# A change to a kernel

A Trainium2 kernel in raw Bass. Each change is traced through the code before it is run; then its result is given, and at the end why.

## The inputs

From the reference program:

~~~python
kernel_name = 'mk_seq_postln_d1_jaxref_r4_864b27'
_drawn_inputs = setup_inputs
def setup_inputs(seed: int=0):
    np.random.seed(seed)
    _w = jnp.asarray
    def _L0_attn_setup():
        import jax, jax.numpy as jnp
        import numpy as np
        B, L, DM = (4, 512, 256)
        key = jax.random.key(seed)
        ks = jax.random.split(key, 13)
        n = lambda k, shape, s=1.0: jax.random.normal(k, shape, dtype=jnp.float32) * s
        W_SCALE = 0.02
        K_SCALE = 0.02
        return {'u': n(ks[0], (B, L, DM)), 'Wq': n(ks[1], (DM, DM), W_SCALE), 'bq': n(ks[2], (DM,), W_SCALE), 'Wk': n(ks[3], (DM, DM), W_SCALE), 'bk': n(ks[4], (DM,), W_SCALE), 'Wv': n(ks[5], (DM, DM), W_SCALE), 'bv': n(ks[6], (DM,), W_SCALE), 'k_kernel': n(ks[7], (DM, L), K_SCALE), 'k_D': n(ks[8], (DM,)), 'ssm_kernel': n(ks[9], (DM, L), K_SCALE), 'D': n(ks[10], (DM,)), 'Wo': n(ks[11], (DM, DM), W_SCALE), 'bo': n(ks[12], (DM,), W_SCALE)}
    _L0_attn_in = _L0_attn_setup()
    def _L0_ffn_setup():
        import jax, jax.numpy as jnp
        import numpy as np
        import math
        BETA = 0.9
        THRESHOLD = 1.0
        NUM_STEPS = 5
        ALPHA = 2.0
        @jax.custom_vjp
        def spike_fn(u):
            return (u > 0).astype(u.dtype)
        def _spike_fwd(u):
            return (spike_fn(u), u)
        def _spike_bwd(u, g):
            s = jnp.pi / 2.0 * ALPHA * u
            return (g * (ALPHA / 2.0) / (1.0 + s * s),)
        spike_fn.defvjp(_spike_fwd, _spike_bwd)
        key = jax.random.key(seed)
        k1, k2, k3 = jax.random.split(key, 3)
        n_embd = 256
        x = jax.random.normal(k1, (4, 512, n_embd), dtype=jnp.float32)
        W_fc = jax.random.normal(k2, (4 * n_embd, n_embd), dtype=jnp.float32) / math.sqrt(n_embd)
        W_proj = jax.random.normal(k3, (n_embd, 4 * n_embd), dtype=jnp.float32) / math.sqrt(4 * n_embd)
        return {'x': x, 'W_fc': W_fc, 'W_proj': W_proj}
    _L0_ffn_in = _L0_ffn_setup()
    _d = {'L0_attn_u': _L0_attn_in['u'], 'L0_attn_Wq': _L0_attn_in['Wq'], 'L0_attn_bq': _L0_attn_in['bq'], 'L0_attn_Wk': _L0_attn_in['Wk'], 'L0_attn_bk': _L0_attn_in['bk'], 'L0_attn_Wv': _L0_attn_in['Wv'], 'L0_attn_bv': _L0_attn_in['bv'], 'L0_attn_k_kernel': _L0_attn_in['k_kernel'], 'L0_attn_k_D': _L0_attn_in['k_D'], 'L0_attn_ssm_kernel': _L0_attn_in['ssm_kernel'], 'L0_attn_D': _L0_attn_in['D'], 'L0_attn_Wo': _L0_attn_in['Wo'], 'L0_attn_bo': _L0_attn_in['bo'], 'L0_ffn_W_fc': _L0_ffn_in['W_fc'], 'L0_ffn_W_proj': _L0_ffn_in['W_proj']}
    _x0 = _d['L0_attn_u']
    _d['L0_attn_u'] = jax.random.normal(jax.random.fold_in(jax.random.key(seed), 1), (16, 512, 256), dtype=_x0.dtype)
    del _x0
    return _d
def setup_inputs(seed=0):
    import zlib
    import numpy as np
    out = dict(_drawn_inputs(seed))
    spreads = {}
    factors = {'L0_attn_bq': 8.0,
     'L0_attn_bk': 8.0,
     'L0_attn_bv': 8.0,
     'L0_attn_k_kernel': 5.25,
     'L0_attn_k_D': 2.704,
     'L0_attn_ssm_kernel': 5.227}
    for name, (base, spread) in spreads.items():
        noise = np.random.default_rng([zlib.crc32(name.encode()), seed]).standard_normal(out[name].shape)
        drawn = base * np.exp(spread * noise) if base else spread * noise
        out[name] = jnp.asarray(drawn.astype(out[name].dtype))
    for name, factor in factors.items():
        out[name] = (out[name] * factor).astype(out[name].dtype)
    return out
~~~

## The kernel

This version passes the check below. Parts that the changes do not touch are left out, as marked.

~~~python
from contextlib import ExitStack
import concourse.bass as bass
from concourse import mybir
ALU = mybir.AluOpType
ACT = mybir.ActivationFunctionType
F32 = mybir.dt.float32
F16 = mybir.dt.float16
BF16 = mybir.dt.bfloat16
I32 = mybir.dt.int32
AX = mybir.AxisListType
P = 128
B, L, D, F = 16, 512, 256, 1024
NI = L // P
DT = D // P
FT = F // P
TOK = B * L
COL = NI * B
CH = 32
NC = D // CH
G = 8
GPC = CH // G
NG = D // G
HG = G // 2
HP = P // 2
ROWS = P + D * 2 * L
NU = 8
UP = TOK // NU
EPS = 1e-5
X1S = 2.0 ** 10
cW, cK1, cK2, cF, cP, cH, cLK, cLV, cBK, cBV, cL1 = range(11)
NST = 11
def spike_thresholds():
    import numpy as np
    one, beta = np.float32(1.0), np.float32(0.9)
    def spikes(bits):
        y = np.array(bits, np.int32).view(np.float32)
        mem, n = np.float32(0.0), 0
        for _ in range(5):
            reset = one if mem > one else np.float32(0.0)
            mem = np.float32(np.float32(np.float32(beta * mem) + y) - reset)
            n += bool(mem > one)
        return n
    found = []
    for n in range(1, 6):
        low, high = 0, int(np.array(4.0, np.float32).view(np.int32))
        while high - low > 1:
            mid = (low + high) // 2
            if spikes(mid) >= n:
                high = mid
            else:
                low = mid
        found.append(float(np.array(low, np.int32).view(np.float32)))
    return found
def build(nc, uT, u, wcat, wk_n, wv_n, bias, bo, k1, k2, kd1, kd2, woT, wfT, wpT, out):
    theta = spike_thresholds()
    STAIRS = 2 * len(theta)
    w16_dram = nc.dram_tensor("w16_dram", [P, NC, 2, DT * 3 * CH], F16, kind="Internal").ap()
    kpad_dram = nc.dram_tensor("kpad_dram", [2, 2, ROWS], F16, kind="Internal").ap()
    with ExitStack() as ctx:
        def sb(name, shape, dt):
            return ctx.enter_context(nc.sbuf_tensor(name, shape, dt))
        def sem(name):
            return ctx.enter_context(nc.semaphore(name))
        qy = sb("qy", [P, D * COL], F32)
        ident = sb("ident", [P, P], F32)
        st = sb("st", [P, 16], F32)
        gm = sb("gm", [P, 16], F32)
        um = sb("um", [P, NU + 2], F32)
        gu = sb("gu", [P, 1], F32)
        m2 = sb("m2", [P, 4], F32)
        s1 = sb("s1", [P, 6], F32)
        i1 = sb("i1", [P, 6], F32)
        s2 = sb("s2", [P, 3], F32)
        i2 = sb("i2", [P, 3], F32)
        srh = sb("srh", [P, 1], F32)
        tmp1 = sb("tmp1", [P, 16], F32)
        al = sb("al", [P, 8], F32)
        th = sb("th", [P, 8], F32)
        cell = sb("cell", [P, 2], F32)
        eps = sb("eps", [P, NI], F32)
        half_neg = sb("half_neg", [P, NI], F32)
        KB = 256
        arena = sb("arena", [P, 628 * KB // 4], F32)
        at = [0]
        def part(kb, shape, dt, pattern=None, **dims):
            a = arena[:, int(at[0]):int(at[0] + kb * KB)]
            at[0] += kb * KB
            if dt != F32:
                a = a.bitcast(dt)
            return a.rearrange(pattern, **dims) if pattern else a
# ... lines 91 to 100 left out
        T = part(6 * 8, None, F16, "p (k c a n) -> p k c a n", k=6, c=HG, a=2)
# ... lines 102 to 108 left out
        w_st = part(6, None, F32, "p (c x) -> p c x", c=NC)
        wn_st = part(4, None, F32, "p (c t n) -> p c t n", c=2, t=DT)
        kd_st = part(0.25, None, F32)[:, 0:2 * DT].rearrange("p (c t) -> p c t", c=2)
        at[0] = 0
        wf16 = part(8, None, F16, "p (a t n) -> p a t n", a=2, t=DT)
        wp16 = part(8, None, F16, "p (a t n) -> p a t n", a=2, t=FT)
        wo = part(2, None, F32, "p (t n) -> p t n", t=DT)
        bo_b = part(1, None, F32)
        stage_at = at[0]
        wf_st = part(8, None, F32, "p (t n) -> p t n", t=DT)
        wp_st = part(8, None, F32, "p (t n) -> p t n", t=FT)
        at[0] = stage_at
        hh = part(8, None, F32, "p (r n) -> p r n", r=4)
        h16 = part(16, None, F16, "p (a f n) -> p a f n", a=2, f=FT)
        yT = part(4, None, F32, "p (t n) -> p t n", t=DT)
        rb = part(4, None, F32, "p (i n) -> p i n", i=NI)
        ub = part(8, None, F32, "p (r i n) -> p r i n", r=2, i=NI)
        yst = part(8, None, F32, "p (r i n) -> p r i n", r=2, i=NI)
        x1 = part(8, None, F32, "p (r i n) -> p r i n", r=2, i=NI)
        x16 = part(8, None, F16, "p (r a t n) -> p r a t n", r=2, a=2, t=DT)
        rl = part(16, None, F32, "p (r n) -> p r n", r=FT)
# ... lines 130 to 137 left out
        ps = ctx.enter_context(nc.psum_tensor("ps", [P, 8, 512], F32))
        PA = ps[:, 0:4, :]
        PAS = (PA, ps[:, 4:8, :])
        PC1 = ps[:, 4:6, :]
        PC2 = ps[:, 6:8, :]
        PT = ps[:, 0:2, :]
        PW = ps[:, 2:4, :]
        PH = ps[:, 4:6, :]
        PD = ps[:, 6:8, :]
# ... lines 147 to 152 left out
        vlink = sem("vlink")
        scales1, scale_u, scales2 = sem("scales1"), sem("scale_u"), sem("scales2")
# ... lines 155 to 161 left out
        c1_half, c2_half = sem("c1_half"), sem("c2_half")
        w16_out = sem("w16_out")
        ld_wcur = [sem(f"ld_wcur{r}") for r in range(2)]
        proj, proj_read = sem("proj"), sem("proj_read")
        ktmp_ready, k_hi, k_lo = sem("ktmp_ready"), sem("k_hi"), sem("k_lo")
        kv_ready, kv_hi, kv_lo = sem("kv_ready"), sem("kv_hi"), sem("kv_lo")
        y_ready = sem("y_ready")
        ld_wo = sem("ld_wo")
        ld_t = [sem(f"ld_t{n}") for n in range(2)]
        ub_ready, yst_ready = sem("ub_ready"), sem("yst_ready")
        y_turned, yT_ready, wo_done, r_ready = sem("y_turned"), sem("yT_ready"), sem("wo_done"), sem("r_ready")
        ve_ready = [sem(f"ve_ready{n}") for n in range(2)]
        rs_ready, nm_ready, x1_ready = sem("rs_ready"), sem("nm_ready"), sem("x1_ready")
        rs2_ready, nm2_ready, ob_ready = sem("rs2_ready"), sem("nm2_ready"), sem("ob_ready")
        x_turned, x_hi, x_lo = sem("x_turned"), sem("x_hi"), sem("x_lo")
        up_done, rl_ready, hh_ready = sem("up_done"), sem("rl_ready"), sem("hh_ready")
        h_hi, h_lo = sem("h_hi"), sem("h_lo")
        down_done, stair, x2_ready = sem("down_done"), sem("stair"), sem("x2_ready")
        sum_ready, sum2_ready = sem("sum_ready"), sem("sum2_ready")
        moments = [sem(f"moments{n}") for n in range(2)]
        st2_done, gm2_done, scales3 = sem("st2_done"), sem("gm2_done"), sem("scales3")
        stored = [sem(f"stored{n}") for n in range(2)]
        block = ctx.enter_context(nc.Block())
        GC = G * COL
        HC = HG * COL
        ust = qy[:, :].rearrange("p (t n) -> p t n", t=DT)
        ysrc = qy[:, :].rearrange("p (d i b) -> p i d b", d=D, i=NI)
        def quarter_of(a, quarter):
            return a.rearrange("p (d i b) -> p b i d", d=CH, i=NI)[:, 4 * quarter:4 * quarter + 4]
        def dense(a):
            return a.rearrange("p (b i d) -> p b i d", b=4, i=NI)
        def group_of(s):
            return (s % GPC) * GC
        def windows_of(conv, s, half, last=False):
            if conv == 0:
                return T[:, s % 2 * 2 + half]
            return T2[:, half] if last and s >= GPC and s % 2 == 0 else T[:, 4 + half]
        def shifted(windows):
            t = windows.rearrange("p c a n -> p (c a) n")
            return t[HP:P, :, HP:L], t[0:HP, :, 0:L - HP]
        PAIR = 2 * GPC
        def phase1(eng, step):
            with eng.Fori(0, NC // 2 - 1) as pair:
                for s in range(PAIR):
                    step(s, pair * PAIR, True)
            last = (NC // 2 - 1) * PAIR
            for s in range(PAIR):
                step(s, last, s < GPC)
        @block.sync
        def _(sp):
# ... lines 212 to 219 left out
            def load_windows(conv, half, g):
                row = HG * 2 * L
                first = kpad_dram[conv, 0, P + (2 * g + half) * row:]
                second_place = conv == 1 and g >= NG - GPC and g % 2 == 0
                slot = 6 + half if second_place else 4 + half if conv else g % 2 * 2 + half
                windows = windows_of(conv, g % PAIR, half, g >= NG - PAIR)
                sp.dma_start(windows[0:HP].rearrange("p c a n -> p (c a n)"),
                             bass.AP(first.tensor, first.offset, [[ROWS - HP // 2, 2], [-1, HP // 2], [1, row]])
                             ).then_inc(t_in[slot], 16)
            def load_w(chunk, r):
                sp.dma_start(wcur[:, r].rearrange("p a t x -> p (a t x)"),
                             w16_dram[:, bass.ds(chunk, 1)].rearrange("p c a x -> p (c a x)")
                             ).then_inc(ld_wcur[r], 16)
# ... lines 233 to 239 left out
            def load_windows2(g):
                for half in range(2):
                    before = g - 1 if g <= NG - GPC else g - 2
                    if g != NG - GPC:
                        sp.wait_ge(c2_half, 2 * before + half + 1)
                    load_windows(1, half, g)
            for s in range(NG):
# ... lines 247 to 250 left out
                if s == NG - GPC:
                    sp.wait_ge(c1_half, 2 * s)
                if s >= NG - GPC:
                    load_windows2(s)
                if s + 2 < NG:
                    for half in range(2):
                        sp.wait_ge(c1_half, 2 * s + half + 1)
                        load_windows(0, half, s + 2)
                if 0 < s < NG - GPC:
                    load_windows2(s)
                if s == NG - GPC - 1:
                    sp.wait_ge(proj, GPC * NC)
                if s == NG - 3:
                    sp.dma_start(wf_st, wfT.rearrange("(t p) n -> p t n", p=P)).then_inc(ld_wf, 16)
                if s == NG - 2:
                    sp.dma_start(wp_st, wpT.rearrange("(t p) n -> p t n", p=P)).then_inc(ld_wp, 16)
            sp.dma_start(wo, woT.rearrange("(t p) n -> p t n", p=P)).then_inc(ld_wo, 16)
            sp.dma_start(bo_b[:, 0:D], bo.partition_broadcast(P)).then_inc(ld_wo, 16)
            sp.wait_ge(c2_half, 2 * (NG - 1))
            def load_u(b, r):
                sp.dma_start(ub[:, r], u[bass.ds(b * NI, NI)].rearrange("i p n -> p i n")).then_inc(ld_t[r], 16)
            def store(b, r):
                sp.wait_ge(ob_ready, b + 1)
                sp.dma_start(out[bass.ds(b * NI, NI)].rearrange("i p n -> p i n"), ob[:, r]).then_inc(stored[r], 16)
            load_u(0, 0)
            load_u(1, 1)
            with sp.Fori(0, B // 2 - 1) as pair:
                for r in range(2):
                    b = pair * 2 + r
                    sp.wait_ge(r_ready, b + 1)
                    load_u(b + 2, r)
                    store(b, r)
# ... lines 283 to 287 left out
        def _(act):
# ... lines 289 to 318 left out
            def k_part(quarter, r, n):
                act.wait_ge(ktmp_ready, n + 1)
                nc.scalar.activation(quarter_of(k16[:, r, 0], quarter), dense(ktmp[:, quarter % 2]), ACT.Copy
                                     ).then_inc(k_hi, 1)
            def copy_windows(s, g, half):
                act.wait_ge(c1_masked, 2 * g + half + 1)
                nc.scalar.activation(*shifted(windows_of(0, s, half)), ACT.Copy).then_inc(c1_copied, 1)
            def step(s, base, more):
                if not (isinstance(base, int) and base + s == NG - 1):
                    copy_windows(s + 1, base + s + 1, 0)
                    if not (isinstance(base, int) and base + s + 1 >= NG - GPC):
                        copy_windows(s + 1, base + s + 1, 1)
                if more:
                    k_part(s % GPC, (s // GPC + 1) % 2, base + s + GPC)
                act.wait_ge(kv_ready, base + s + 1)
                nc.scalar.activation(kv16[:, s % 2, 0], vbuf[:, s // GPC, group_of(s):group_of(s) + GC], ACT.Copy
                                     ).then_inc(kv_hi, 1)
# ... lines 336 to 342 left out
                for s in range(PAIR):
                    step(s, pair * PAIR, True)
            for s in range(PAIR):
                step(s, NG - PAIR, s < GPC)
            def y_turn(i):
                act.wait_ge(y_turned, i + 1)
                nc.scalar.activation(yT, PT, ACT.Copy).then_inc(yT_ready, 1)
            def norm(half, i, r):
                src, dst = (rb, x1[:, r]) if half == 0 else (x2, ob[:, r])
                act.wait_ge((nm_ready, nm2_ready)[half], i + 1)
                for j in range(NI):
                    last = nc.scalar.activation(dst[:, j], src[:, j], ACT.Identity, bias=nm[:, half, j:j + 1],
                                                scale=rs[:, half, j:j + 1])
                last.then_inc((x1_ready, ob_ready)[half], 1)
            def x_turn(i, r):
                act.wait_ge(x_turned, i + 1)
                nc.scalar.activation(x16[:, r, 0], PT, ACT.Copy, scale=X1S).then_inc(x_hi, 1)
            def hidden_relu(i, f):
                act.wait_ge(up_done, i * FT + f + 1)
                if not isinstance(i, int) or i >= 1:
                    act.wait_ge(hh_ready, i * FT + f - FT + 1)
                nc.scalar.activation(rl[:, f], PH[:, f % 2], ACT.Relu, scale=al[:, 4:5]).then_inc(rl_ready, 1)
            def hidden_hi(i, f):
                act.wait_ge(hh_ready, i * FT + f + 1)
                nc.scalar.activation(h16[:, 0, f], hh[:, f % 4], ACT.Copy).then_inc(h_hi, 1)
            def body(i, r, first, last):
                if not first and not last:
                    y_turn(i + 1)
                if not first:
                    act.wait_ge(down_done, i * 2)
                for f in range(FT + 4):
                    if f < FT:
                        hidden_relu(i, f)
                    if f >= 4:
                        hidden_hi(i, f - 4)
                if not first:
                    act_store_wait(i, r)
                    norm(1, i - 1, 1 - r)
                if not last:
                    norm(0, i + 1, 1 - r)
                    x_turn(i + 1, 1 - r)
            def act_store_wait(i, r):
                if isinstance(i, int):
                    if i >= 3:
                        act.wait_ge(stored[1 - r], 16 * ((i - 1) // 2))
                elif r == 0:
                    act.wait_ge(stored[1], (i // 2 if False else stored_turn[0]) * 16)
                else:
                    act.wait_ge(stored[0], stored_turn[1] * 16)
            stored_turn = [0, 0]
            act.wait_ge(y_ready, NG)
            nc.scalar.activation(yst[:, 0], ysrc[:, :, :, 0], ACT.Copy).then_inc(yst_ready, 1)
            y_turn(0)
            act.wait_ge(scales3, 1)
            nc.scalar.activation(wf16[:, 0], wf_st, ACT.Copy, scale=s1[:, cF:cF + 1]).then_inc(f_hi, 1)
            nc.scalar.activation(wp16[:, 0], wp_st, ACT.Copy, scale=s1[:, cP:cP + 1]).then_inc(f_hi, 1)
            y_turn(1)
            norm(0, 0, 0)
            x_turn(0, 0)
            body(0, 0, True, False)
# ... lines 403 to 413 left out
        def _(pool):
# ... lines 415 to 436 left out
            def k_part(quarter, r, n):
                pool.wait_ge(k_hi, n + 1)
                nc.gpsimd.tensor_tensor(quarter_of(k16[:, r, 1], quarter), dense(ktmp[:, quarter % 2]),
                                        quarter_of(k16[:, r, 0], quarter), ALU.subtract).then_inc(k_lo, 1)
            def step(s, base, more):
                if more:
                    k_part(s % GPC, (s // GPC + 1) % 2, base + s + GPC)
                pool.wait_ge(kv_hi, base + s + 1)
                nc.gpsimd.tensor_tensor(kv16[:, s % 2, 1], vbuf[:, s // GPC, group_of(s):group_of(s) + GC],
                                        kv16[:, s % 2, 0], ALU.subtract).then_inc(kv_lo, 1)
            for quarter in range(GPC):
                k_part(quarter, 0, quarter)
            phase1(pool, step)
            pool.wait_ge(st2_done, 1)
            nc.gpsimd.partition_all_reduce(gm[:, cF:cF + 3], st[:, cF:cF + 3], P, bass.bass_isa.ReduceOp.max
                                           ).then_inc(gm2_done, 1)
            def gather(i, r):
                if not isinstance(i, int):
                    pool.wait_ge(y_turned, i - 1)
                nc.gpsimd.tensor_copy(yst[:, r], ysrc[:, :, :, bass.ds(i, 1)].rearrange("p i d b -> p i (d b)")
                                      ).then_inc(yst_ready, 1)
            def add_bo(i, r, nth):
                pool.wait_ge(ld_t[r], 16 * nth)
                nc.gpsimd.tensor_tensor(ub[:, r], ub[:, r],
                                        bo_b[:, 0:D].unsqueeze(1).to_broadcast([P, NI, D]), ALU.add
                                        ).then_inc(ub_ready, 1)
            def h_part(i, f):
                pool.wait_ge(h_hi, i * FT + f + 1)
                nc.gpsimd.tensor_tensor(h16[:, 1, f], hh[:, f % 4], h16[:, 0, f], ALU.subtract).then_inc(h_lo, 1)
            def root(half, i):
                pool.wait_ge((r_ready, x2_ready)[half], i + 1)
                nc.gpsimd.tensor_tensor(ve[:, half], mv[:, half, :, 1], eps[:, :], ALU.add
                                        ).then_inc(ve_ready[half], 1)
                pool.wait_ge(ve_ready[half], i + 1)
                nc.gpsimd.tensor_tensor(rs[:, half], ve[:, half], half_neg[:, :], ALU.pow
                                        ).then_inc((rs_ready, rs2_ready)[half], 1)
# ... lines 473 to 479 left out
            def body(i, r, nth, left):
                for f in range(FT):
                    h_part(i, f)
                if left:
                    root(0, i + 1)
                if left > 1:
                    gather(i + 2, r)
                    add_bo(i + 2, r, nth)
                root(1, i)
# ... lines 489 to 494 left out
        def _(pe):
# ... lines 496 to 533 left out
            def conv1(s, g, k_ready):
                pe.wait_ge(k_lo, k_ready)
                if not isinstance(g, int) or g >= 2:
                    pe.wait_ge(kv_ready, g - 1)
                convolve(0, PC1[:, s % 2], lambda a, ch: k16[:, s // GPC, a,
                                                             group_of(s) + ch * COL:group_of(s) + (ch + 1) * COL],
                         s, g + 1, c1_half)
            def conv2(s, g):
                pe.wait_ge(kv_lo, g + 1)
                if not isinstance(g, int) or g >= 2:
                    pe.wait_ge(y_ready, g - 1)
                convolve(1, PC2[:, s % 2], lambda a, ch: kv16[:, s % 2, a, ch * COL:(ch + 1) * COL],
                         s, g + 1, c2_half, isinstance(g, int) and g >= NG - PAIR)
            def step(s, base, more, first=False):
                g = base + s
                if more:
                    if s % GPC == 0:
                        pe.wait_ge(ld_wcur[(s // GPC + 1) % 2], (chunk_reg[0] + s // GPC + 1) * 16)
                    project(s % GPC, (s // GPC + 1) % 2, g + GPC)
                conv1(s, g, base + (s // GPC + 1) * GPC)
                if not first:
                    conv2((s - 1) % PAIR, g - 1)
# ... lines 556 to 566 left out
            def turn(src, done):
                for i in range(NI):
                    for t in range(DT):
                        last = nc.tensor.transpose(PT[:, t, i * P:(i + 1) * P], src[:, i, t * P:(t + 1) * P],
                                                   ident[:, :])
                last.then_inc(done, 1)
            def turn_y(i, r):
                pe.wait_ge(yst_ready, i + 1)
                if not isinstance(i, int) or i >= 2:
                    pe.wait_ge(x_lo, i)
                    pe.wait_ge(x_hi, i)
                turn(yst[:, r], y_turned)
            def project_out(i):
                pe.wait_ge(yT_ready, i + 1)
                if not isinstance(i, int) or i >= 1:
                    pe.wait_ge(r_ready, i)
                for j in range(NI):
                    for t in range(DT):
                        last = nc.tensor.matmul(PW[:, j // 2, (j % 2) * D:(j % 2 + 1) * D], yT[:, t, j * P:(j + 1) * P],
                                                wo[:, t], start=(t == 0), stop=(t == DT - 1))
                last.then_inc(wo_done, 1)
            def turn_x(i, r):
                pe.wait_ge(x1_ready, i + 1)
                if isinstance(i, int) and i == 0:
                    pe.wait_ge(yT_ready, 2)
                turn(x1[:, r], x_turned)
            def up(i, r):
                pe.wait_ge(x_hi, i + 1)
                pe.wait_ge(x_lo, i + 1)
                for f in range(FT):
                    if not (isinstance(i, int) and i == 0 and f < 2):
                        pe.wait_ge(rl_ready, i * FT + f - 1)
                    k = 0
                    for t in range(DT):
                        for w, x in ((0, 0), (0, 1), (1, 0)):
                            last = nc.tensor.matmul(PH[:, f % 2], wf16[:, w, t, f * P:(f + 1) * P], x16[:, r, x, t],
                                                    start=(k == 0), stop=(k == 3 * DT - 1))
                            k += 1
                    last.then_inc(up_done, 1)
            def down_part(i, j, f, h, w, first, last):
                return nc.tensor.matmul(PD[:, j // 2, (j % 2) * D:(j % 2 + 1) * D],
                                        h16[:, h, f, j * P:(j + 1) * P], wp16[:, w, f], start=first, stop=last)
            def down_first(i):
                if not isinstance(i, int) or i >= 1:
                    pe.wait_ge(stair, i * STAIRS)
                for f in range(FT):
                    pe.wait_ge(h_hi, i * FT + f + 1)
                    for j in (0, 2):
                        for w in range(2):
                            down_part(i, j, f, 0, w, f == 0 and w == 0, False)
                for f in range(FT):
                    pe.wait_ge(h_lo, i * FT + f + 1)
                    for j in (0, 2):
                        down_part(i, j, f, 1, 0, False, f == FT - 1)
            def down(i, j):
                for f in range(FT):
                    for h, w in ((0, 0), (0, 1), (1, 0)):
                        last = down_part(i, j, f, h, w, f == 0 and (h, w) == (0, 0), f == FT - 1 and h == 1)
                last.then_inc(down_done, 1)
            def body(i, r, last):
                if not last and not (isinstance(i, int) and i == 0):
                    turn_y(i + 1, 1 - r)
                up(i, r)
                if not last:
                    project_out(i + 1)
                down_first(i)
                down(i, 1)
                if not last:
                    turn_x(i + 1, 1 - r)
                down(i, 3)
            pe.wait_ge(id_done, 1)
            turn_y(0, 0)
            pe.wait_ge(ld_wo, 32)
            project_out(0)
            turn_y(1, 1)
            turn_x(0, 0)
            pe.wait_ge(f_lo, 2)
            pe.wait_ge(f_hi, 2)
            body(0, 0, False)
            with pe.Fori(0, B // 2 - 1) as pair:
# ... lines 647 to 650 left out
        def _(dve):
            links = [0]
            def link(ins):
                links[0] += 1
                ins.then_inc(vlink, 1)
                dve.wait_ge(vlink, links[0])
            def pow2(dst, inv, src, tmp):
                link(nc.vector.tensor_scalar(tmp, src, 1e-12, None, ALU.max))
                link(nc.vector.tensor_scalar(tmp.bitcast(I32), tmp.bitcast(I32), 0x7F800000, None, ALU.bitwise_and))
                link(nc.vector.tensor_scalar(dst.bitcast(I32), tmp.bitcast(I32), -1.0, float(268 << 23),
                                             ALU.mult, ALU.add))
                link(nc.vector.tensor_scalar(inv.bitcast(I32), dst.bitcast(I32), -1.0, float(254 << 23),
                                             ALU.mult, ALU.add))
# ... lines 664 to 669 left out
            def max_abs(dst, src, axis=AX.XY):
                link(nc.vector.tensor_reduce(dst, src, axis, ALU.max, apply_absolute_value=True))
            def max_of_row_sums(col, src, n):
                link(nc.vector.tensor_reduce(tmp1[:, 0:n], src, AX.X, ALU.add, apply_absolute_value=True))
                max_abs(st[:, col:col + 1], tmp1[:, 0:n], AX.X)
# ... lines 675 to 682 left out
            for col, s in ((cBK, 0), (cBV, 1)):
                max_abs(st[:, col:col + 1], bias_b[:, :, s])
            dve.wait_ge(vlink, links[0])
            nc.vector.tensor_copy(st[:, NST:NST + 1], st[:, 0:1]).then_inc(st_done, 1)
            dve.wait_ge(gm_done, 1)
            pow2(s1[:, 0:3], i1[:, 0:3], gm[:, 0:3], tmp1[:, 0:3])
            nc.vector.memset(st[:, cF:cF + 3], 0.0).then_inc(scales1, 1)
            for n in range(NU):
                dve.wait_ge(ld_u[n], 16)
                max_abs(um[:, n:n + 1], ust[:, :, n * UP:(n + 1) * UP])
            nc.vector.tensor_reduce(um[:, NU:NU + 1], um[:, 0:NU], AX.X, ALU.max).then_inc(um_done, 1)
            dve.wait_ge(gu_done, 1)
            pow2(s2[:, 0:1], i2[:, 0:1], gu[:, :], tmp1[:, 0:1])
            nc.vector.memset(cell[:, 0:1], 0.0).then_inc(scale_u, 1)
            link(nc.vector.tensor_scalar(tmp1[:, 0:1], gu[:, :], gm[:, cLV:cLV + 1], gm[:, cBV:cBV + 1],
                                         ALU.mult, ALU.add))
# ... lines 699 to 714 left out
            def split_u(n):
                dve.wait_ge(u_hi, n + 1)
                cols = slice(n * UP, (n + 1) * UP)
                nc.vector.scalar_tensor_tensor(u16[:, 1, :, cols], ust[:, :, cols], s2[:, 0:1], u16[:, 0, :, cols],
                                               ALU.mult, ALU.subtract).then_inc(u_lo, 1)
# ... lines 720 to 730 left out
                        nc.vector.scalar_tensor_tensor(dst, src, al[:, 0:1], bb, ALU.mult, ALU.add
                                                       ).then_inc(ktmp_ready, 1)
                    else:
                        last = nc.vector.tensor_tensor(dst, src.rearrange("p (b i) d -> p b i d", i=NI),
                                                       bb.rearrange("p (b i) d -> p b i d", i=NI), ALU.add)
                last.then_inc(proj_read, 1)
            def final(g):
                return isinstance(g, int) and g >= NG - PAIR
            def mask(conv, s, g, half):
                if conv == 0:
                    dve.wait_ge(t_in[s % 2 * 2 + half], 8 * (g - s % 2) + 16)
                elif isinstance(g, int) and g >= NG - GPC:
                    nth = (g - (NG - GPC)) // 2 + 1
                    dve.wait_ge(t_in[4 + half] if g % 2 else t_in[6 + half],
                                16 * (NG - GPC + nth if g % 2 else nth))
                else:
                    dve.wait_ge(t_in[4 + half], 16 * (g + 1))
                tri = windows_of(conv, s, half, final(g))[0:HP].rearrange("p c a n -> p (c a) n")[:, :, 0:HP]
                nc.vector.tensor_tensor(tri, tri, causal[0:HP, 0:HP].unsqueeze(1).to_broadcast([HP, 2 * HG, HP]),
                                        ALU.mult).then_inc((c1_masked, c2_masked)[conv], 1)
            def windows1(s, g):
                for half in range(2):
                    mask(0, s, g, half)
                if isinstance(g, int) and g >= NG - GPC:
                    dve.wait_ge(c1_masked, 2 * g + 2)
                    nc.vector.tensor_copy(*shifted(windows_of(0, s, 1))).then_inc(c1_copied_v, 1)
            def windows2(s, g):
                for half in range(2):
                    mask(1, s, g, half)
                for half in range(2):
                    dve.wait_ge(c2_masked, 2 * g + half + 1)
                    nc.vector.tensor_copy(*shifted(windows_of(1, s, half, final(g)))).then_inc(c2_copied, 1)
# ... lines 763 to 774 left out
            def times_v(s, g, n):
                dve.wait_ge(c1_half, 2 * g + 2)
                dve.wait_ge(proj_read, n)
                v = vbuf[:, s // GPC, group_of(s):group_of(s) + GC]
                nc.vector.scalar_tensor_tensor(v, PC1[:, s % 2], al[:, 2:3], v, ALU.mult, ALU.mult
                                               ).then_inc(kv_ready, 1)
            def times_q(s, g):
                dve.wait_ge(c2_half, 2 * g + 2)
                q = qy[:, bass.ds(g * GC, GC)]
                nc.vector.scalar_tensor_tensor(q, PC2[:, s % 2], al[:, 3:4], q, ALU.mult, ALU.mult
                                               ).then_inc(y_ready, 1)
            def step(s, base, more, chunk, first=False):
                g = base + s
                if not (first and s < 2):
                    times_q((s - 2) % PAIR, g - 2)
                if not (isinstance(base, int) and g == NG - 1):
                    windows1((s + 1) % PAIR, g + 1)
                if not (first and s == 0):
                    windows2((s - 1) % PAIR, g - 1)
                if more:
                    if s % GPC == 0 and not (first and s == 0):
                        dve.wait_ge(kv_lo, g)
                    read_projection(s % GPC, (s // GPC + 1) % 2, g + GPC, chunk + s // GPC + 1)
                times_v(s, g, base + (s // GPC + 1) * GPC)
# ... lines 799 to 809 left out
                if s == PAIR - 2:
                    dve.wait_ge(ld_wf, 16)
                    max_abs(st[:, cF:cF + 1], wf_st)
            windows2(PAIR - 1, NG - 1)
            dve.wait_ge(ld_wp, 16)
            max_abs(st[:, cP:cP + 1], wp_st)
            nc.vector.tensor_scalar(st[:, cH:cH + 1], st[:, cF:cF + 1], st[:, cF:cF + 1], D * D * 1.001,
                                    ALU.mult, ALU.mult).then_inc(st2_done, 1)
            times_q(PAIR - 2, NG - 2)
            times_q(PAIR - 1, NG - 1)
            dve.wait_ge(gm2_done, 1)
            pow2(s1[:, 3:6], i1[:, 3:6], gm[:, 3:6], tmp1[:, 0:3])
            b32 = srh[:, :].bitcast(I32)
            link(nc.vector.tensor_scalar(b32, s1[:, cH:cH + 1].bitcast(I32), 1, None, ALU.logical_shift_right))
            link(nc.vector.tensor_scalar(b32, b32, float(127 << 22), None, ALU.add))
            link(nc.vector.tensor_scalar(b32, b32, 0x7F800000, None, ALU.bitwise_and))
            link(nc.vector.tensor_scalar(al[:, 4:5], srh[:, :], i1[:, cF:cF + 1], 1.0 / X1S, ALU.mult, ALU.mult))
            link(nc.vector.tensor_scalar(tmp1[:, 0:1], srh[:, :], srh[:, :], s1[:, cP:cP + 1], ALU.mult, ALU.mult))
            for n, edge in enumerate(theta):
                last = nc.vector.tensor_scalar(th[:, n:n + 1], tmp1[:, 0:1], edge, None, ALU.mult)
            last.then_inc(scales3, 1)
            dve.wait_ge(f_hi, 1)
            nc.vector.scalar_tensor_tensor(wf16[:, 1], wf_st, s1[:, cF:cF + 1], wf16[:, 0],
                                           ALU.mult, ALU.subtract).then_inc(f_lo, 1)
            dve.wait_ge(f_hi, 2)
            nc.vector.scalar_tensor_tensor(wp16[:, 1], wp_st, s1[:, cP:cP + 1], wp16[:, 0],
                                           ALU.mult, ALU.subtract).then_inc(f_lo, 1)
            def norm_factors(half, i, src):
                dve.wait_ge((sum_ready, sum2_ready)[half], i + 1)
                for j in range(NI):
                    last = nc.vector.bn_stats(bst[:, half, j], src[:, j])
                last.then_inc(moments[half], 1)
                dve.wait_ge(moments[half], i + 1)
                nc.vector.memset(cell[:, half:half + 1], 0.0)
                for j in range(NI):
                    last = nc.vector.bn_aggr(mv[:, half, j], bst[:, half, j])
                last.then_inc((r_ready, x2_ready)[half], 1)
            def norm_shift(half, i):
                dve.wait_ge((rs_ready, rs2_ready)[half], i + 1)
                nc.vector.scalar_tensor_tensor(nm[:, half], mv[:, half, :, 0], -1.0, rs[:, half], ALU.mult, ALU.mult
                                               ).then_inc((nm_ready, nm2_ready)[half], 1)
            def first_sum(i, r):
                dve.wait_ge(wo_done, i + 1)
                dve.wait_ge(ub_ready, i + 1)
                if not isinstance(i, int) or i >= 1:
                    dve.wait_ge(x1_ready, i)
                nc.vector.tensor_tensor(rb.rearrange("p i n -> p (i n)"), PW.rearrange("p a n -> p (a n)"),
                                        ub[:, r].rearrange("p i n -> p (i n)"), ALU.add).then_inc(sum_ready, 1)
                norm_factors(0, i, rb)
                norm_shift(0, i)
            def split_x(i, r):
                dve.wait_ge(x_hi, i + 1)
                nc.vector.scalar_tensor_tensor(x16[:, r, 1], PT, X1S, x16[:, r, 0], ALU.mult, ALU.subtract
                                               ).then_inc(x_lo, 1)
            def square(i, f):
                dve.wait_ge(rl_ready, i * FT + f + 1)
                if not (isinstance(i, int) and i == 0 and f < 4):
                    dve.wait_ge(h_lo, i * FT + f - 3)
                nc.vector.tensor_tensor(hh[:, f % 4], rl[:, f], rl[:, f], ALU.mult).then_inc(hh_ready, 1)
            def spikes(i, half, edges):
                dve.wait_ge(down_done, i * 2 + half + 1)
                y, c = PD[:, half], cnt[:, half * 512:(half + 1) * 512]
                for n in edges:
                    if n == 0:
                        ins = nc.vector.tensor_scalar(c, y, th[:, 0:1], None, ALU.is_gt)
                    else:
                        dve.wait_ge(stair, i * STAIRS + half * len(theta) + n)
                        ins = nc.vector.scalar_tensor_tensor(c, y, th[:, n:n + 1], c, ALU.is_gt, ALU.add)
                    ins.then_inc(stair, 1)
            def second_sum(i, r, first):
                dve.wait_ge(stair, i * STAIRS + STAIRS)
                if not first:
                    dve.wait_ge(ob_ready, i)
                nc.vector.scalar_tensor_tensor(x2.rearrange("p i n -> p (i n)"), cnt, 1.0 / len(theta),
                                               x1[:, r].rearrange("p i n -> p (i n)"), ALU.mult, ALU.add
                                               ).then_inc(sum2_ready, 1)
                norm_factors(1, i, x2)
            first_sum(0, 0)
            split_x(0, 0)
            def body(i, r, first, last):
                for f in range(FT):
                    square(i, f)
                    if f == 0 and not first:
                        norm_shift(1, i - 1)
                if not last:
                    first_sum(i + 1, 1 - r)
                spikes(i, 0, range(0, 3))
                if not last:
                    split_x(i + 1, 1 - r)
                spikes(i, 0, range(3, len(theta)))
                spikes(i, 1, range(0, len(theta)))
                second_sum(i, r, first)
# ... lines 902 to 907 left out
def kernel(**inputs):
# ... lines 909 to 924 left out
    for name, a in arrays.items():
        ins[f"in_{name}"] = np.ascontiguousarray(a)
        args.append(nc.dram_tensor(f"in_{name}", a.shape, mybir.dt.from_np(a.dtype), kind="ExternalInput").ap())
    args.append(nc.dram_tensor("out", (B * NI, P, D), F32, kind="ExternalOutput").ap())
# ... lines 929 to 932 left out
~~~

## The check

Each version is built for the chip and then run in the instruction-level simulator with its race detector on. The run must end, and the outputs must be finite and agree with the reference within bounds. A version can fail by a data race, a semaphore race, a deadlock, NaN or inf, wrong values, a read of memory that it has not written, or a refusal by the build. The simulator fills memory that was never written with NaN and refuses most reads of bytes that still belong to an earlier tile. The race detector takes semaphore waits and drains, with what follows from them, as order. Queue order serves between TensorE's matmuls and transposes, except in the row-tile case below; on another engine it does not order a compute instruction's write after an earlier compute instruction's read, whatever the distance. It also counts as data races, when nothing orders them, two engines on one PSUM bank and 32-partition quadrant, reads included; two matmuls from different row tiles of one tiling mode into one bank and quadrant; and two Pool instructions in which different Q7 cores both read or both write the same 16 partitions, the cores being counted from each operand's start partition. A wait on an engine's compute instruction covers its earlier compute instructions. Most reads of SBUF or PSUM bytes last written under another tensor's name are refused, padding included.

## Change 1, to the kernel above

~~~diff
--- before.py
+++ after.py
@@ -27,8 +27,8 @@
 UP = TOK // NU
 EPS = 1e-5
 X1S = 2.0 ** 10
-cW, cK1, cK2, cF, cP, cH, cLK, cLV, cBK, cBV, cL1 = range(11)
-NST = 11
+cW, cK1, cK2, cF, cP, cH, cO, cLK, cLV, cBK, cBV, cL1 = range(12)
+NST = 12
 def spike_thresholds():
     import numpy as np
     one, beta = np.float32(1.0), np.float32(0.9)
@@ -68,8 +68,8 @@
         um = sb("um", [P, NU + 2], F32)
         gu = sb("gu", [P, 1], F32)
         m2 = sb("m2", [P, 4], F32)
-        s1 = sb("s1", [P, 6], F32)
-        i1 = sb("i1", [P, 6], F32)
+        s1 = sb("s1", [P, 7], F32)
+        i1 = sb("i1", [P, 7], F32)
         s2 = sb("s2", [P, 3], F32)
         i2 = sb("i2", [P, 3], F32)
         srh = sb("srh", [P, 1], F32)
@@ -77,6 +77,8 @@
         al = sb("al", [P, 8], F32)
         th = sb("th", [P, 8], F32)
         cell = sb("cell", [P, 2], F32)
+        ym = sb("ym", [P, NG + 1], F32)
+        sy = sb("sy", [P, 3], F32)
         eps = sb("eps", [P, NI], F32)
         half_neg = sb("half_neg", [P, NI], F32)
         KB = 256
@@ -112,15 +114,16 @@
         at[0] = 0
         wf16 = part(8, None, F16, "p (a t n) -> p a t n", a=2, t=DT)
         wp16 = part(8, None, F16, "p (a t n) -> p a t n", a=2, t=FT)
-        wo = part(2, None, F32, "p (t n) -> p t n", t=DT)
+        wo16 = part(2, None, F16, "p (a t n) -> p a t n", a=2, t=DT)
         bo_b = part(1, None, F32)
         stage_at = at[0]
         wf_st = part(8, None, F32, "p (t n) -> p t n", t=DT)
         wp_st = part(8, None, F32, "p (t n) -> p t n", t=FT)
+        wo_st = part(2, None, F32, "p (t n) -> p t n", t=DT)
         at[0] = stage_at
         hh = part(8, None, F32, "p (r n) -> p r n", r=4)
         h16 = part(16, None, F16, "p (a f n) -> p a f n", a=2, f=FT)
-        yT = part(4, None, F32, "p (t n) -> p t n", t=DT)
+        y16 = part(4, None, F16, "p (a t n) -> p a t n", a=2, t=DT)
         rb = part(4, None, F32, "p (i n) -> p i n", i=NI)
         ub = part(8, None, F32, "p (r i n) -> p r i n", r=2, i=NI)
         yst = part(8, None, F32, "p (r i n) -> p r i n", r=2, i=NI)
@@ -165,11 +168,13 @@
         proj, proj_read = sem("proj"), sem("proj_read")
         ktmp_ready, k_hi, k_lo = sem("ktmp_ready"), sem("k_hi"), sem("k_lo")
         kv_ready, kv_hi, kv_lo = sem("kv_ready"), sem("kv_hi"), sem("kv_lo")
-        y_ready = sem("y_ready")
+        y_ready, y_seen = sem("y_ready"), sem("y_seen")
         ld_wo = sem("ld_wo")
         ld_t = [sem(f"ld_t{n}") for n in range(2)]
         ub_ready, yst_ready = sem("ub_ready"), sem("yst_ready")
-        y_turned, yT_ready, wo_done, r_ready = sem("y_turned"), sem("yT_ready"), sem("wo_done"), sem("r_ready")
+        y_turned, wo_done, r_ready = sem("y_turned"), sem("wo_done"), sem("r_ready")
+        y_hi, y_lo, ym_done, gy_done, scale_y = sem("y_hi"), sem("y_lo"), sem("ym_done"), sem("gy_done"), sem("scale_y")
+        wo_hi, wo_lo = sem("wo_hi"), sem("wo_lo")
         ve_ready = [sem(f"ve_ready{n}") for n in range(2)]
         rs_ready, nm_ready, x1_ready = sem("rs_ready"), sem("nm_ready"), sem("x1_ready")
         rs2_ready, nm2_ready, ob_ready = sem("rs2_ready"), sem("nm2_ready"), sem("ob_ready")
@@ -264,7 +269,7 @@
                     sp.dma_start(wf_st, wfT.rearrange("(t p) n -> p t n", p=P)).then_inc(ld_wf, 16)
                 if s == NG - 2:
                     sp.dma_start(wp_st, wpT.rearrange("(t p) n -> p t n", p=P)).then_inc(ld_wp, 16)
-            sp.dma_start(wo, woT.rearrange("(t p) n -> p t n", p=P)).then_inc(ld_wo, 16)
+            sp.dma_start(wo_st, woT.rearrange("(t p) n -> p t n", p=P)).then_inc(ld_wo, 16)
             sp.dma_start(bo_b[:, 0:D], bo.partition_broadcast(P)).then_inc(ld_wo, 16)
             sp.wait_ge(c2_half, 2 * (NG - 1))
             def load_u(b, r):
@@ -346,7 +351,7 @@
                 step(s, NG - PAIR, s < GPC)
             def y_turn(i):
                 act.wait_ge(y_turned, i + 1)
-                nc.scalar.activation(yT, PT, ACT.Copy).then_inc(yT_ready, 1)
+                nc.scalar.activation(y16[:, 0], PT, ACT.Copy, scale=sy[:, 1:2]).then_inc(y_hi, 1)
             def norm(half, i, r):
                 src, dst = (rb, x1[:, r]) if half == 0 else (x2, ob[:, r])
                 act.wait_ge((nm_ready, nm2_ready)[half], i + 1)
@@ -392,8 +397,10 @@
             stored_turn = [0, 0]
             act.wait_ge(y_ready, NG)
             nc.scalar.activation(yst[:, 0], ysrc[:, :, :, 0], ACT.Copy).then_inc(yst_ready, 1)
+            act.wait_ge(scales3, 1)
+            nc.scalar.activation(wo16[:, 0], wo_st, ACT.Copy, scale=s1[:, cO:cO + 1]).then_inc(wo_hi, 1)
+            act.wait_ge(scale_y, 1)
             y_turn(0)
-            act.wait_ge(scales3, 1)
             nc.scalar.activation(wf16[:, 0], wf_st, ACT.Copy, scale=s1[:, cF:cF + 1]).then_inc(f_hi, 1)
             nc.scalar.activation(wp16[:, 0], wp_st, ACT.Copy, scale=s1[:, cP:cP + 1]).then_inc(f_hi, 1)
             y_turn(1)
@@ -448,8 +455,11 @@
                 k_part(quarter, 0, quarter)
             phase1(pool, step)
             pool.wait_ge(st2_done, 1)
-            nc.gpsimd.partition_all_reduce(gm[:, cF:cF + 3], st[:, cF:cF + 3], P, bass.bass_isa.ReduceOp.max
+            nc.gpsimd.partition_all_reduce(gm[:, cF:cF + 4], st[:, cF:cF + 4], P, bass.bass_isa.ReduceOp.max
                                            ).then_inc(gm2_done, 1)
+            pool.wait_ge(ym_done, 1)
+            nc.gpsimd.partition_all_reduce(sy[:, 0:1], ym[:, NG:NG + 1], P, bass.bass_isa.ReduceOp.max
+                                           ).then_inc(gy_done, 1)
             def gather(i, r):
                 if not isinstance(i, int):
                     pool.wait_ge(y_turned, i - 1)
@@ -577,18 +587,22 @@
                     pe.wait_ge(x_hi, i)
                 turn(yst[:, r], y_turned)
             def project_out(i):
-                pe.wait_ge(yT_ready, i + 1)
+                pe.wait_ge(y_hi, i + 1)
+                pe.wait_ge(y_lo, i + 1)
                 if not isinstance(i, int) or i >= 1:
                     pe.wait_ge(r_ready, i)
                 for j in range(NI):
                     for t in range(DT):
-                        last = nc.tensor.matmul(PW[:, j // 2, (j % 2) * D:(j % 2 + 1) * D], yT[:, t, j * P:(j + 1) * P],
-                                                wo[:, t], start=(t == 0), stop=(t == DT - 1))
+                        for y, w in ((0, 0), (0, 1), (1, 0)):
+                            last = nc.tensor.matmul(PW[:, j // 2, (j % 2) * D:(j % 2 + 1) * D],
+                                                    y16[:, y, t, j * P:(j + 1) * P], wo16[:, w, t],
+                                                    start=(t == 0 and (y, w) == (0, 0)), stop=(t == DT - 1 and y == 1))
                 last.then_inc(wo_done, 1)
             def turn_x(i, r):
                 pe.wait_ge(x1_ready, i + 1)
                 if isinstance(i, int) and i == 0:
-                    pe.wait_ge(yT_ready, 2)
+                    pe.wait_ge(y_hi, 2)
+                    pe.wait_ge(y_lo, 2)
                 turn(x1[:, r], x_turned)
             def up(i, r):
                 pe.wait_ge(x_hi, i + 1)
@@ -636,7 +650,8 @@
                 down(i, 3)
             pe.wait_ge(id_done, 1)
             turn_y(0, 0)
-            pe.wait_ge(ld_wo, 32)
+            pe.wait_ge(wo_lo, 1)
+            pe.wait_ge(wo_hi, 1)
             project_out(0)
             turn_y(1, 1)
             turn_x(0, 0)
@@ -686,7 +701,7 @@
             nc.vector.tensor_copy(st[:, NST:NST + 1], st[:, 0:1]).then_inc(st_done, 1)
             dve.wait_ge(gm_done, 1)
             pow2(s1[:, 0:3], i1[:, 0:3], gm[:, 0:3], tmp1[:, 0:3])
-            nc.vector.memset(st[:, cF:cF + 3], 0.0).then_inc(scales1, 1)
+            nc.vector.memset(st[:, cF:cF + 4], 0.0).then_inc(scales1, 1)
             for n in range(NU):
                 dve.wait_ge(ld_u[n], 16)
                 max_abs(um[:, n:n + 1], ust[:, :, n * UP:(n + 1) * UP])
@@ -734,6 +749,10 @@
                         last = nc.vector.tensor_tensor(dst, src.rearrange("p (b i) d -> p b i d", i=NI),
                                                        bb.rearrange("p (b i) d -> p b i d", i=NI), ALU.add)
                 last.then_inc(proj_read, 1)
+            def max_y(g):
+                dve.wait_ge(y_ready, g + 1)
+                nc.vector.tensor_reduce(ym[:, bass.ds(g, 1)], qy[:, bass.ds(g * GC, GC)], AX.X, ALU.max,
+                                        apply_absolute_value=True).then_inc(y_seen, 1)
             def final(g):
                 return isinstance(g, int) and g >= NG - PAIR
             def mask(conv, s, g, half):
@@ -789,6 +808,8 @@
                     times_q((s - 2) % PAIR, g - 2)
                 if not (isinstance(base, int) and g == NG - 1):
                     windows1((s + 1) % PAIR, g + 1)
+                if not (first and s < 2):
+                    max_y(g - 2)
                 if not (first and s == 0):
                     windows2((s - 1) % PAIR, g - 1)
                 if more:
@@ -813,12 +834,18 @@
             windows2(PAIR - 1, NG - 1)
             dve.wait_ge(ld_wp, 16)
             max_abs(st[:, cP:cP + 1], wp_st)
+            dve.wait_ge(ld_wo, 32)
+            max_abs(st[:, cO:cO + 1], wo_st)
             nc.vector.tensor_scalar(st[:, cH:cH + 1], st[:, cF:cF + 1], st[:, cF:cF + 1], D * D * 1.001,
                                     ALU.mult, ALU.mult).then_inc(st2_done, 1)
             times_q(PAIR - 2, NG - 2)
             times_q(PAIR - 1, NG - 1)
+            for g in (NG - 2, NG - 1):
+                max_y(g)
+            dve.wait_ge(y_seen, NG)
+            nc.vector.tensor_reduce(ym[:, NG:NG + 1], ym[:, 0:NG], AX.X, ALU.max).then_inc(ym_done, 1)
             dve.wait_ge(gm2_done, 1)
-            pow2(s1[:, 3:6], i1[:, 3:6], gm[:, 3:6], tmp1[:, 0:3])
+            pow2(s1[:, 3:7], i1[:, 3:7], gm[:, 3:7], tmp1[:, 0:4])
             b32 = srh[:, :].bitcast(I32)
             link(nc.vector.tensor_scalar(b32, s1[:, cH:cH + 1].bitcast(I32), 1, None, ALU.logical_shift_right))
             link(nc.vector.tensor_scalar(b32, b32, float(127 << 22), None, ALU.add))
@@ -828,6 +855,18 @@
             for n, edge in enumerate(theta):
                 last = nc.vector.tensor_scalar(th[:, n:n + 1], tmp1[:, 0:1], edge, None, ALU.mult)
             last.then_inc(scales3, 1)
+            dve.wait_ge(gy_done, 1)
+            pow2(sy[:, 1:2], sy[:, 2:3], sy[:, 0:1], tmp1[:, 8:9])
+            link(nc.vector.tensor_tensor(al[:, 5:6], sy[:, 2:3], i1[:, cO:cO + 1], ALU.mult))
+            nc.vector.memset(cell[:, 0:1], 0.0).then_inc(scale_y, 1)
+            dve.wait_ge(wo_hi, 1)
+            nc.vector.scalar_tensor_tensor(wo16[:, 1], wo_st, s1[:, cO:cO + 1], wo16[:, 0],
+                                           ALU.mult, ALU.subtract).then_inc(wo_lo, 1)
+            def split_y(i):
+                dve.wait_ge(y_hi, i + 1)
+                nc.vector.scalar_tensor_tensor(y16[:, 1], PT, sy[:, 1:2], y16[:, 0], ALU.mult, ALU.subtract
+                                               ).then_inc(y_lo, 1)
+            split_y(0)
             dve.wait_ge(f_hi, 1)
             nc.vector.scalar_tensor_tensor(wf16[:, 1], wf_st, s1[:, cF:cF + 1], wf16[:, 0],
                                            ALU.mult, ALU.subtract).then_inc(f_lo, 1)
@@ -853,9 +892,12 @@
                 dve.wait_ge(ub_ready, i + 1)
                 if not isinstance(i, int) or i >= 1:
                     dve.wait_ge(x1_ready, i)
-                nc.vector.tensor_tensor(rb.rearrange("p i n -> p (i n)"), PW.rearrange("p a n -> p (a n)"),
-                                        ub[:, r].rearrange("p i n -> p (i n)"), ALU.add).then_inc(sum_ready, 1)
+                nc.vector.scalar_tensor_tensor(rb.rearrange("p i n -> p (i n)"), PW.rearrange("p a n -> p (a n)"),
+                                               al[:, 5:6], ub[:, r].rearrange("p i n -> p (i n)"), ALU.mult, ALU.add
+                                               ).then_inc(sum_ready, 1)
                 norm_factors(0, i, rb)
+                if isinstance(i, int) and i == 0:
+                    split_y(1)
                 norm_shift(0, i)
             def split_x(i, r):
                 dve.wait_ge(x_hi, i + 1)
@@ -888,6 +930,8 @@
             split_x(0, 0)
             def body(i, r, first, last):
                 for f in range(FT):
+                    if f == 0 and not first and not last:
+                        split_y(i + 1)
                     square(i, f)
                     if f == 0 and not first:
                         norm_shift(1, i - 1)
~~~

### Trace

1. The hunks, in order.
- `cO` becomes column 6. `cLK..cL1` move to 7..11, and NST = 12 (`st`, `gm`, width 16).
- `s1`, `i1` grow to 7 columns. `ym` [P, 33] and `sy` [P, 3] are new.
- Arena: `wo16` takes the place of `wo`, `wo_st` (2) follows `wp_st`, and `y16` replaces `yT`.
- Semaphores: `y_seen`, `y_hi`, `y_lo`, `ym_done`, `gy_done`, `scale_y`, `wo_hi`, `wo_lo` in; `yT_ready` out.
- SP loads `wo_st`.
- ACT: `y_turn` scales into `y16[:, 0]` and `wo16[:, 0]` is new. The `scales3` wait moves up, and a `scale_y` wait comes in.
- Pool: the reduction covers 4 columns; a second reduction writes `sy[:, 0:1]`.
- PE: three F16 products per t into PW (banks 2-3), with new waits.
- DVE: 4-column memset, `max_y`, a maximum of `wo_st`, `pow2` on 3:7, scales from `sy`, `split_y`, and `al[:, 5:6]` in `first_sum`.

2. Do the shapes fit? One unit of `part` is 256 floats, 1 KiB. `wo16` is 2*2*256*2 = 2048 B at 16-18 KiB. `bo_b` stays at 18-19, `wf_st` at 19-27, `wp_st` at 27-35, `wo_st` at 35-37. Later `hh` is 19-27, `h16` 27-43, and `y16` 2*2*512*2 = 4096 B at 43-47. Everything after `y16` keeps its address.

3. Space in bytes: `qy` 65536, `arena` 160768, `ident` 512, and the small tensors shown before the change 432; in all 227248. Growth is 132 + 12 + 8 = 152, giving 227400 against 229376 (224 KiB). The old version already exceeded the roughly 208 KiB which the Trainium skill's SBUF page calls usable after descriptor scratch, and it built, so that reserve does not bind here. Lines 130 to 137 may hold more small tensors, so the exact total cannot be formed; the growth is small.

4. Does the `wo_st` load hit live phase-1 data at 35-37 KiB? SP issues it after the loop, past `sp.wait_ge(proj, GPC * NC)`. `wf_st` and `wp_st`, just below, rest on the same wait, which suits a 64 KiB `u16` spanning this range. `T2` also has an address in left-out lines, and it is live until the last convolutions. If it covered 35-37 there would be a race. The old unguarded loads covered 16-35, so `T2` is not there; 0-16, under `wf16` and `wp16`, would suit. This is not decided by printed lines, and nothing shown puts `T2` at 35.

5. Who overwrites `wo_st`? Its bytes are `h16[:, 1, 0:2]`, written by Pool in `h_part(0, 0)` and `h_part(0, 1)`, the first after `h_hi` 1. That follows `hh_ready` 1 from `square(0, 0)` on DVE, issued after DVE's split of `wo16`. A wait on an engine's compute instruction covers its earlier compute instructions. ACT's read of `wo_st` precedes its `h_hi`. Closed.

6. Column shift: `st[:, NST:NST + 1]` is column 12, inside 16. `gm[:, cF:cF + 4]` is columns 3..6, and `pow2(s1[:, 3:7], ...)` reads exactly those, `cO` = 6 included. `max_abs(st[:, cO:cO + 1], wo_st)` writes column 6 before `st2_done`. Could the first reduction read an unwritten column 6? Its range and any early fill of `st` are left out. A literal three-column fill there would be a fault, but none is shown.

7. `max_y`. At step g it takes g-2, after `times_q` of that group. First trip: s = 2, g = 0, waits `y_ready` 1, writes `ym[:, 0]`. Middle: g = 17 takes 15, waits 16. Last step: g = 31 takes 29; the tail does 30 and 31. That makes 32 increments of `y_seen`, and `dve.wait_ge(y_seen, NG)` guards the final reduce. `link` is not used inside it, so the Python counter stays right in the Fori. Later writes of `qy` go to other groups. Closed.

8. Can the DVE wait `dve.wait_ge(ld_wo, 32)`, ahead of `times_q(30)`, deadlock? SP's last windows load needs `c2_half` for group 29, and `windows2(PAIR - 1, NG - 1)` on DVE has already consumed that load. SP then issues the `wo_st` and `bo_b` loads with no wait between: 16 + 16 = 32. Closed.

9. Tail cycle: `ym_done` -> Pool reduction -> `gy_done` -> DVE `scale_y` -> ACT `y_turn(0)`. Pool's first reduction needs only `st2_done`. DVE waits `gm2_done`, which does not depend on ACT's tail. ACT needs `y_ready` 32 and `scales3`, both earlier on DVE. The two Pool reductions touch distinct tensors from partition 0. Internal scratch of the reduction: the Trainium skill does not say. No cycle.

10. Scale values: `pow2` gives exponent 268-E, so the largest |y| lands in [2^14, 2^15), below the F16 maximum; `sy[:, 2]` is the exact inverse. `tmp1[:, 8:9]` misses `tmp1[:, 0:1]`, which the thresholds read. `al[:, 5:6]` is inv_y * inv_wo, applied in `first_sum`, which undoes both. Column 5 is not used in printed lines. hi*hi + hi*lo + lo*hi drops only lo*lo, about 2^-22 relative. Sums stay below 2^38. Values hold.

11. Accumulation in PW: start only at t = 0 with (0, 0), stop at t = 1 with y = 1. Slices j = 0 and 1 share a bank, one after the other. The start of j = 1 clears written-bits, not data, as the Trainium skill's PSUM page states, and j = 0 is complete. Closed.

12. PT and `y16` at the start. PE `turn_y(0)`, ACT `y_hi` 1, DVE `split_y(0)` after `y_hi` 1, giving `y_lo` 1. PE waits `wo_lo`, `wo_hi`, then `y_hi` 1 and `y_lo` 1, and only then turns y 1 into PT. ACT's `y_turn(1)` waits `y_turned` 2, which covers `project_out(0)`'s reads of `y16` and, through `y_lo` 1, DVE's read. `split_y(1)` waits `y_hi` 2; `turn_x(0)` waits `y_hi` 2 and `y_lo` 2. ACT and DVE never read PT together.

13. Does `split_y(1)` inside `first_sum(0, 0)` block itself? It waits `y_hi` 2, from ACT after the `wf16` and `wp16` copies, whose waits are met. `y_turned` 2 needs Pool's gather of 1. Even if the left-out Pool code puts `root(0, 0)` first, `r_ready` 1 comes from `norm_factors`, before `split_y(1)`. ACT runs `norm(0, 0, 0)` only after `y_turn(1)`. No cycle.

14. Steady trip, i = 5: PE `turn_y(6)` waits `x_lo` 6 and `x_hi` 6 from body 4. Pool's gather of 6 lies in body 4, before `root(1, 4)`. ACT `y_turn(6)` opens its body 5, giving `y_hi` 7. DVE `split_y(6)` opens DVE body 5 on `y_hi` 7, giving `y_lo` 7. `project_out(6)` waits 7 on both, and `turn_x(6)` follows it, so PT is free. The read of `y16[:, 1]` by `project_out(5)` precedes `turn_y(6)` on PE, so `split_y(6)` is ordered after it. i = 14 gives `split_y(15)`; i = 15 is last and splits nothing. In all 16 increments of each.

15. Operand legality: DVE's new instructions have at most one PSUM tensor input and write F16 only to SBUF, from partition 0. Pool touches SBUF only. The seven net semaphores are few against the 256 on the core, of which some are reserved.

16. Weighing: no certain fault was met. The riskiest new access is the `wo_st` load at 35-37 KiB, closed as far as printed by `sp.wait_ge(proj, GPC * NC)`. PT's new second reader is closed by `pe.wait_ge(y_lo, i + 1)`. What remains is `T2`'s address and the early fill of `st`, both unseen. The forecast is a pass.

Verdict before the run: it passes the check (chance of passing: 83 in 100).

### Result

The version passed the check.

## Why change 1 passed

A near version failed with a data race:

~~~text
RaceCondition: Single-core race (core 0)
WRITE(tmp1) without proper synchronization with prior op READ(tmp1) which is DVE instruction #465, but this WRITE is only synchronized with DVE instructions through #460.
Prior Instruction I-10548 : DVE TensorScalarPtr out=[dt.float32@th_set+4:[[8, 128], [1, 1]]] in=[dt.float32@tmp1_set:[[16, 128], [1, 1]], 1.0839784145355225] op0=AluOpType.mult reverse0=False op1=AluOpType.bypass reverse1=False apply_transpose=False is_tensor_scalar_addr=False is_scalar_tensor_tensor=False is_tensor_tensor_scan=False negate_second_output=False  update:S[scales3]++1
[cut]
~~~

From that version to this one:

~~~diff
--- before.py
+++ after.py
@@ -857,5 +857,5 @@
             last.then_inc(scales3, 1)
             dve.wait_ge(gy_done, 1)
-            pow2(sy[:, 1:2], sy[:, 2:3], sy[:, 0:1], tmp1[:, 0:1])
+            pow2(sy[:, 1:2], sy[:, 2:3], sy[:, 0:1], tmp1[:, 8:9])
             link(nc.vector.tensor_tensor(al[:, 5:6], sy[:, 2:3], i1[:, cO:cO + 1], ALU.mult))
             nc.vector.memset(cell[:, 0:1], 0.0).then_inc(scale_y, 1)
~~~

The easiest place to break is the scratch column of the new `pow2(sy[:, 1:2], sy[:, 2:3], sy[:, 0:1], tmp1[:, 8:9])`.

Just before it, five threshold instructions read `tmp1[:, 0:1]`. They use no `link`; only the last one increments `scales3`, and the vector engine never waits on that semaphore. `dve.wait_ge(gy_done, 1)` does not cover them either, because it leads back through `ym_done`, which is issued earlier.

The near version passed `tmp1[:, 0:1]`, so the first operation of `pow2`, the `ALU.max` write of `tmp`, overwrote that column with nothing ordering it after those reads. The message names that pair's reader: #465, output `th_set+4`, with `update:S[scales3]++1`, which is the last threshold. Order reached only #460, likely the linked write of `tmp1[:, 0:1]` just before the five.

The deciding rule is the check's: outside TensorE, queue order does not order a compute instruction's write after an earlier compute instruction's read. Column 8 is disjoint from column 0, so no order is needed. The earlier `pow2` calls reuse `tmp1` behind linked instructions. No chip run shows either version (not run).

The trace in hindsight. Step 10 decided it: "`tmp1[:, 8:9]` misses `tmp1[:, 0:1]`, which the thresholds read". It gave this one clause, without saying that nothing orders those reads before a later write, and step 16 ranked the `wo_st` load as riskiest instead.

Recounted and right: 227248 + 152 = 227400 bytes, 32 increments of `y_seen`, 32 on `ld_wo`, and 16 each of `y_hi` and `y_lo`.

Step 4 (address of `T2`, span of `u16`) and step 6 (early fill of `st`) rested on left-out lines. Step 9 left the reduction's scratch open. The result settles these for the simulator: no race or unwritten read followed from them.

To carry over. When a new vector-engine sequence reuses a scratch column, list the earlier readers of that column on the same engine and find a wait that covers the last of them, or check that the columns are disjoint. A wait on another engine's later result covers only what was issued before the increment that chain starts from.
